# A change to a kernel

A Trainium2 kernel in Tile for eight cores. Each change is traced through the code before it is run; then its result is given, and at the end why.

## The inputs

From the reference program:

~~~python
kernel_name = 'mk_adaln_ffn_d1_seqx_r4_3d3f42'
~~~

The reference program's inputs, by name, type and shape, before any split over the cores:

~~~text
x: bfloat16 [64, 64, 256]
cond_256: bfloat16 [64, 64]
L0_cond_rms_w: bfloat16 [256]
L0_cond_wg_W: bfloat16 [256, 8]
L0_cond_wg_b: bfloat16 [8]
L0_cond_gg_W: bfloat16 [64, 8]
L0_cond_gg_b: bfloat16 [8]
L0_cond_W1: bfloat16 [8, 256, 512]
L0_cond_b1: bfloat16 [8, 512]
L0_cond_W2: bfloat16 [8, 512, 512]
L0_cond_b2: bfloat16 [8, 512]
L0_cond_W3: bfloat16 [8, 512, 256]
L0_cond_b3: bfloat16 [8, 256]
L0_ffn_weight: bfloat16 [256, 256]
L0_ffn_bias: bfloat16 [256]
~~~

## The kernel

This version passes the check below.

~~~python
from concourse import mybir
from concourse.libnrt import PhysicalAddress, get_dma_mask_from_physical, logical_to_physical_core_id
F32 = mybir.dt.float32
BF16 = mybir.dt.bfloat16
FP16 = mybir.dt.float16
U32 = mybir.dt.uint32
I32 = mybir.dt.int32
ACT = mybir.ActivationFunctionType
OP = mybir.AluOpType
AX = mybir.AxisListType
ENG = mybir.EngineType
GROUPS = [list(range(8))]
MAGIC = 1536.0
CAP = 256
def input_shard_spec():
    ax = ("core_a", "core_b", "hbm")
    return {"x": (ax, None, None), "cond_256": (ax, None)}
def kernel(tc, ins, outs):
    nc = tc.nc
    out = outs[0]
    x, cond = ins["x"], ins["cond_256"]
    E = 8
    V, S, T, G, D = nc.vector, nc.scalar, nc.tensor, nc.gpsimd, nc.sync
    with (
        tc.sbuf_pool(name="const", bufs=1) as const,
        tc.sbuf_pool(name="wts", bufs=8) as wts,
        tc.sbuf_pool(name="act", bufs=2) as actp,
        tc.psum_pool(name="pacc", bufs=1) as pacc,
        tc.psum_pool(name="ps", bufs=6) as ps,
    ):
        def ptile(shape, dt, name):
            return ps.tile(shape, dt, name=name, tag="ps")
        xk = const.tile([128, 4, 256], BF16, name="xk")
        wg = const.tile([128, 2, 8], BF16, name="wg")
        rw = const.tile([128, 2], BF16, name="rw")
        condb = const.tile([8, 64], BF16, name="condb")
        gg = const.tile([66, 8], BF16, name="gg")
        b12 = const.tile([16, 512], BF16, name="b12")
        b3b = const.tile([8, 256], BF16, name="b3b")
        fw = const.tile([128, 2, 256], BF16, name="fw")
        fb = const.tile([128, 256], BF16, name="fb")
        W1s = [wts.tile([128, 2, 512], BF16, name="w1") for _ in range(E)]
        W2s = [wts.tile([128, 4, 512], BF16, name="w2") for _ in range(E)]
        W3s = [wts.tile([128, 4, 256], BF16, name="w3") for _ in range(E)]
        def load_expert(e):
            D.dma_start(out=W1s[e][:], in_=ins["L0_cond_W1"][e].rearrange("(p c) m -> p c m", c=2))
            D.dma_start(out=W2s[e][:], in_=ins["L0_cond_W2"][e].rearrange("(p c) m -> p c m", c=4))
            D.dma_start(out=W3s[e][:], in_=ins["L0_cond_W3"][e].rearrange("(p c) m -> p c m", c=4))
        with tc.manual_schedule(engines={ENG.SP}):
            D.dma_start(out=xk[:], in_=x[:, :, :].rearrange("b s h -> (b s) h").rearrange("(p t) h -> p t h", t=4))
            D.dma_start(out=wg[:], in_=ins["L0_cond_wg_W"][:, :].rearrange("(p c) e -> p c e", c=2))
            D.dma_start(out=rw[:], in_=ins["L0_cond_rms_w"][:].rearrange("(p c) -> p c", c=2))
            D.dma_start(out=condb[:], in_=cond[:, :])
            D.dma_start(out=gg[0:64, :], in_=ins["L0_cond_gg_W"][:, :])
            D.dma_start(out=b12[0:8, :], in_=ins["L0_cond_b1"][:, :])
            D.dma_start(out=b12[8:16, :], in_=ins["L0_cond_b2"][:, :])
            load_expert(0)
            D.dma_start(out=b3b[:], in_=ins["L0_cond_b3"][:, :])
            for e in range(1, E):
                load_expert(e)
                if e == 2:
                    D.dma_start(out=fw[:], in_=ins["L0_ffn_weight"][:, :].rearrange("(c p) k -> p c k", p=128))
                    D.dma_start(out=fb[:], in_=ins["L0_ffn_bias"][:].unsqueeze(0).broadcast_to([128, 256]))
        ident = const.tile([128, 128], BF16, name="ident")
        tri = const.tile([128, 128], BF16, name="tri")
        onesb = const.tile([128, 128], BF16, name="onesb")
        ones128 = const.tile([128, 128], F32, name="ones128")
        iot8 = const.tile([128, 4, 8], F32, name="iot8")
        iota512 = const.tile([128, 512], FP16, name="iota512")
        R = const.tile([128, 4, 8, 2], FP16, name="R")
        h2s = [const.tile([128, 4, CAP], BF16, name=f"h2_{i}") for i in range(2)]
        ys = [const.tile([128, 2, 256], BF16, name=f"y_{i}") for i in range(2)]
        eps = const.tile([128, 1], F32, name="eps")
        condT = const.tile([66, 8, 16], BF16, name="condT")
        identf = const.tile([128, 128], F32, name="identf")
        xb = const.tile([128, 4, 256], F32, name="xb")
        one1 = const.tile([1, 1], I32, name="one1")
        magic = const.tile([128, 1], F32, name="magic")
        negm = const.tile([1, 128], FP16, name="negm")
        pwarm = ptile([128, 128], F32, "pwarm")
        def warm(n):
            for _ in range(n):
                T.matmul(pwarm[:], lhsT=onesb[:], rhs=onesb[:], start=True, stop=True, skip_group_check=True)
        with tc.manual_schedule(engines={ENG.Pool, ENG.DVE, ENG.Activation, ENG.PE}):
            S.preload_act_table_set("natural_log_exp_and_others")
            G.memset(ident[:], 0.0)
            G.affine_select(out=ident[:], in_=ident[:], compare_op=OP.not_equal, fill=1.0, base=0,
                            pattern=[[-1, 128]], channel_multiplier=1)
            G.dma_start(out=gg[64:65, :], in_=ins["L0_cond_gg_b"][:].unsqueeze(0))
            G.dma_start(out=gg[65:66, :], in_=ins["L0_cond_wg_b"][:].unsqueeze(0))
            G.memset(tri[:], 0.0)
            G.affine_select(out=tri[:], in_=tri[:], compare_op=OP.is_ge, fill=1.0, base=0,
                            pattern=[[-1, 128]], channel_multiplier=1)
            G.iota(iot8[:], pattern=[[0, 4], [1, 8]], base=0, channel_multiplier=0, allow_small_or_imprecise_dtypes=True)
            G.iota(iota512[:], pattern=[[1, 512]], base=1, channel_multiplier=0, allow_small_or_imprecise_dtypes=True)
            G.iota(R[:, :, :, 0], pattern=[[128, 4], [0, 8]], base=1, channel_multiplier=1, allow_small_or_imprecise_dtypes=True)
            V.memset(onesb[:], 1.0)
            V.memset(one1[:], 1)
            V.memset(eps[:], 1e-6)
            V.memset(magic[:], MAGIC)
            V.memset(negm[:], -MAGIC)
            V.memset(condT[64:66, :, :], 1.0)
            warm(22)
            for t_ in h2s + ys:
                V.memset(t_[:], 0.0)
            V.memset(ones128[:], 1.0)
            V.tensor_scalar(identf[:], ident[:], 1.0 / 127.0, None, op0=OP.mult)
            ssq = const.tile([128, 4], F32, name="ssq")
            junk = const.tile([128, 256], F32, name="junk")
            for t in range(4):
                S.activation(junk[:], xk[:, t, :], ACT.Square, accum_out=ssq[:, t:t + 1])
            pts = [ptile([128, 512], BF16, "pst") for _ in range(2)]
            for c in range(2):
                for t in range(4):
                    T.transpose(pts[c][:, t * 128:(t + 1) * 128], xk[:, t, c::2], ident[:])
            pc = ptile([64, 8], BF16, "pc")
            warm(2)
            wgf = const.tile([128, 2, 8], F32, name="wgf")
            wghl = const.tile([128, 2, 16], BF16, name="wghl")
            V.tensor_tensor(wgf[:], wg[:], rw[:].unsqueeze(2).broadcast_to([128, 2, 8]), op=OP.mult)
            V.tensor_copy(wghl[:, :, 0:8], wgf[:])
            V.tensor_tensor(wghl[:, :, 8:16], wgf[:], wghl[:, :, 0:8], op=OP.subtract)
            xT = const.tile([128, 2, 512], BF16, name="xT")
            for c in range(2):
                V.tensor_copy(xT[:, c, :], pts[c][:])
            rstd = const.tile([128, 4], F32, name="rstd")
            S.activation(rstd[:], ssq[:], ACT.Ln, bias=eps[:], scale=1.0 / 256.0)
            S.activation(rstd[:], rstd[:], ACT.Exp, scale=-0.5)
            pl = ptile([128, 4, 8], F32, "pl")
            for c in range(2):
                for t in range(4):
                    for h in range(2):
                        T.matmul(pl[:, t, :], lhsT=xT[:, c, t * 128:(t + 1) * 128], rhs=wghl[:, c, h * 8:h * 8 + 8],
                                 start=(t == 0 and c == 0 and h == 0), stop=(c == 1 and h == 1), skip_group_check=True)
                if c == 0:
                    warm(1)
                    T.transpose(pc[:], condb[:], ident[0:8, 0:8])
                    V.tensor_copy(condT[0:64, :, :], pc[:].unsqueeze(2).broadcast_to([64, 8, 16]))
            warm(2)
            pg = ptile([128, 8], F32, "pg")
            T.matmul(pg[:], lhsT=condT[:].rearrange("p a b -> p (a b)"), rhs=gg[:], start=True, stop=True)
            gen = const.tile([128, 8], F32, name="gen")
            S.copy(gen[:], pg[:])
            warm(2)
            pbb = ptile([128, 4, 16], BF16, "pbb")
            for c in range(4):
                T.transpose(pbb[:, c, :], b12[:, c::4], ident[0:16, 0:16])
            bb = const.tile([128, 4, 16], F32, name="bb")
            S.copy(bb[:], pbb[:])
            warm(21)
            lg = const.tile([128, 4, 8], F32, name="lg")
            V.tensor_tensor(lg[:], pl[:], rstd[:].unsqueeze(2).broadcast_to([128, 4, 8]), op=OP.mult)
            V.tensor_tensor(lg[:], lg[:], gen[:].unsqueeze(1).broadcast_to([128, 4, 8]), op=OP.add)
            top = const.tile([128, 4, 8], F32, name="top")
            topi = const.tile([128, 4, 8], U32, name="topi")
            for t in range(4):
                V.max(top[:, t, :], lg[:, t, :])
            for t in range(4):
                V.max_index(topi[:, t, :], top[:, t, :], lg[:, t, :])
            topf = const.tile([128, 4, 2], F32, name="topf")
            V.tensor_copy(topf[:], topi[:, :, 0:2])
            m0 = const.tile([128, 4, 8], F32, name="m0")
            m1 = const.tile([128, 4, 8], F32, name="m1")
            V.tensor_tensor(m0[:], iot8[:], topf[:, :, 0:1].broadcast_to([128, 4, 8]), op=OP.is_equal)
            V.tensor_tensor(m1[:], iot8[:], topf[:, :, 1:2].broadcast_to([128, 4, 8]), op=OP.is_equal)
            M = const.tile([128, 4, 8], BF16, name="M")
            V.tensor_tensor(M[:], m0[:], m1[:], op=OP.add)
            pp = ptile([128, 5, 8], F32, "pp")
            T.matmul(pp[:, 0:4, :], lhsT=tri[:], rhs=M[:], start=True, stop=False, skip_group_check=True)
            for k in range(4):
                nb = 4 - k
                T.matmul(pp[:, k + 1:5, :], lhsT=onesb[:], rhs=M[:, k:k + 1, :].broadcast_to([128, nb, 8]),
                         start=False, stop=(k == 3), skip_group_check=True)
            ex = const.tile([128, 4, 8], F32, name="ex")
            V.tensor_tensor(ex[:], top[:], top[:, :, 0:1].broadcast_to([128, 4, 8]), op=OP.subtract)
            S.activation(ex[:], ex[:], ACT.Exp)
            cnt = const.tile([1, 33], I32, name="cnt")
            late = const.tile([128, 4, 8], BF16, name="late")
            gt = const.tile([1, 8], F32, name="gt")
            V.tensor_scalar(cnt[:, 0:8], pp[0:1, 4, :], 1.0, float(CAP), op0=OP.max, op1=OP.min)
            posm = const.tile([128, 4, 8], F32, name="posm")
            V.scalar_tensor_tensor(posm[:], pp[:, 0:4, :], 1.0, M[:], op0=OP.add, op1=OP.mult)
            V.tensor_scalar(late[:], pp[:, 0:4, :], 128.0, None, op0=OP.is_ge)
            warm(8)
            pn = ptile([1, 8], F32, "pn")
            for tt in range(4):
                T.matmul(pn[:], lhsT=onesb[:, 0:1], rhs=late[:, tt, :], start=(tt == 0), stop=(tt == 3))
        why = "counts of a 0/1 mask over 512 tokens, clamped above"
        _, (one_v,) = nc.values_load_multi_w_load_instructions(
            one1[0:1, 0:1], engines=[ENG.PE, ENG.Activation, ENG.DVE], min_val=1, max_val=1,
            skip_runtime_bounds_check_because="a constant")
        def shapes(eng, vals, base, mk):
            regs = [eng.shape_register(base + e) for e in range(E)]
            for h in range(2):
                eng.move_shape(regs[4 * h:4 * h + 4], [mk(v) for v in vals[4 * h:4 * h + 4]])
            return regs
        one = lambda v: [(1, v), (1, one_v), (1, one_v), (1, one_v)]
        back = lambda v: [(-1, v), (1, one_v), (1, one_v), (1, one_v)]
        two = lambda v: [(1, v), (CAP, 2), (1, one_v), (1, one_v)]
        pct = ptile([8, 512], BF16, "pct")
        cwT = const.tile([8, 512], BF16, name="cwT")
        cT = [pacc.tile([128, 512], F32, name=f"cT{hc}") for hc in range(2)]
        P = [None] * E
        xg = [None] * E
        gs = [None] * E
        pt_ = [None] * E
        tws = [None] * E
        def gen_P(e):
            P[e] = actp.tile([128, 4, CAP], BF16, name="P", bufs=3)
            for tt in range(4):
                V.tensor_scalar(P[e][:, tt, :], iota512[:, 0:CAP], posm[:, tt, e:e + 1], None, op0=OP.is_equal)
        def gather(e):
            g = gs[e] = ptile([128, 2, CAP], F32, "g")
            for hc in range(2):
                for tt in range(4):
                    T.matmul(g[:, hc, :].shape_from_register(peA[e]), lhsT=xk[:, tt, hc::2],
                             rhs=P[e][:, tt, :].shape_from_register(peA[e]), start=(tt == 0), stop=(tt == 3))
        def gather_evac(e):
            g = gs[e]
            xg[e] = actp.tile([128, 2, CAP], BF16, name="xg")
            if e == 0:
                S.activation(xg[e][:, 0, :].shape_from_register(acA[e]), g[:, 0, :].shape_from_register(acA[e]), ACT.Copy)
                V.tensor_copy(xg[e][:, 1, :].shape_from_register(dvA[e]), g[:, 1, :].shape_from_register(dvA[e]))
            else:
                S.activation(xg[e][:].shape_from_register(acG[e]), g[:].shape_from_register(acG[e]), ACT.Copy)
        def tokw(e):
            tw = ptile([128, 2, 2], F32, "tw")
            for j in range(2):
                for tt in range(4):
                    T.matmul(tw[:, j, :], lhsT=P[e][:, tt, j * 128:(j + 1) * 128], rhs=R[:, tt, e, :],
                             start=(tt == 0), stop=(tt == 3))
            tws[e] = actp.tile([128, 2, 2], F32, name="tws")
            V.tensor_copy(tws[e][:], tw[:])
        def gen_PT(e):
            pt_[e] = actp.tile([128, 2, 512], BF16, name="ptw", bufs=3)
            V.tensor_scalar(pt_[e][:, 0, :], iota512[:], tws[e][:, 0, 0:1], tws[e][:, 0, 1:2], op0=OP.is_equal, op1=OP.mult)
            V.tensor_scalar(pt_[e][:, 1, ::-1].shape_from_register(dvC[e]), iota512[:, ::-1].shape_from_register(dvC[e]),
                            tws[e][:, 1, 0:1], tws[e][:, 1, 1:2], op0=OP.is_equal, op1=OP.mult)
        def evac_relu(e, dst, src, bias, m):
            if m % 2 == 0:
                S.activation(dst.shape_from_register(acA[e]), src.shape_from_register(acA[e]), ACT.Relu, bias=bias)
            else:
                V.tensor_scalar(dst.shape_from_register(dvA[e]), src.shape_from_register(dvA[e]), bias, 0.0, op0=OP.add, op1=OP.max)
        def l1(e):
            h1 = actp.tile([128, 4, CAP], BF16, name="h1")
            for m in range(4):
                p1 = ptile([128, CAP], F32, "p1")
                for c in range(2):
                    T.matmul(p1[:].shape_from_register(peA[e]), lhsT=W1s[e][:, c, m::4],
                             rhs=xg[e][:, c, :].shape_from_register(peA[e]), start=(c == 0), stop=(c == 1))
                evac_relu(e, h1[:, m, :], p1[:], bb[:, m, e:e + 1], m)
            return h1
        def l2(e, h1):
            h2 = h2s[e % 2]
            for m in range(4):
                p2 = ptile([128, CAP], F32, "p2")
                for c in range(4):
                    T.matmul(p2[:].shape_from_register(peA[e]), lhsT=W2s[e][:, c, m::4],
                             rhs=h1[:, c, :].shape_from_register(peA[e]), start=(c == 0), stop=(c == 3))
                evac_relu(e, h2[:, m, :], p2[:], bb[:, m, 8 + e:9 + e], m)
            return h2
        def l3(e, h2):
            y = ys[e % 2]
            for j in range(2):
                py = ptile([128, 256], F32, "py")
                for c in range(4):
                    o_, r_ = py[:], W3s[e][:, c, :]
                    if j:
                        o_, r_ = o_.shape_from_register(peL[e]), r_.shape_from_register(peL[e])
                    T.matmul(o_, lhsT=h2[:, c, j * 128:(j + 1) * 128], rhs=r_, start=(c == 0), stop=(c == 3))
                if j:
                    V.tensor_copy(y[:, j, :].shape_from_register(dvL[e]), py[:].shape_from_register(dvL[e]))
                else:
                    S.copy(y[:, j, :], py[:])
        def l3_last(e, h2):
            y = ys[e % 2]
            for hc in range(2):
                cs = slice(hc * 128, hc * 128 + 128)
                for j in range(2):
                    py = ptile([128, 128], F32, "py")
                    for c in range(4):
                        T.matmul(py[:], lhsT=h2[:, c, j * 128:(j + 1) * 128], rhs=W3s[e][:, c, cs], start=(c == 0), stop=(c == 3))
                    (V.tensor_copy if j else S.copy)(y[:, j, cs], py[:])
        def combine_half(e, hc):
            y = ys[e % 2]
            for j in range(2):
                o_ = cT[hc][:, ::-1] if j else cT[hc][:]
                reg = (peC1 if j else peC0)[e]
                T.matmul(o_.shape_from_register(reg), lhsT=y[:, j, hc * 128:(hc + 1) * 128],
                         rhs=(pt_[e][:, j, ::-1] if j else pt_[e][:, j, :]).shape_from_register(reg), start=False,
                         stop=(e == E - 1 and j == 1), skip_group_check=True)
        def combine(e):
            for hc in range(2):
                combine_half(e, hc)
        fabs = const.tile([128, 2], F32, name="fabs")
        wsc = const.tile([128, 1], F32, name="wsc")
        thr = const.tile([128, 2], F32, name="thr")
        qpos = const.tile([128, 2, 256], BF16, name="qpos")
        qw = const.tile([128, 2, 256], BF16, name="qw")
        qwT = const.tile([128, 2, 256], FP16, name="qwT")
        csum = const.tile([1, 256], FP16, name="csum")
        ones16 = const.tile([128, 1], FP16, name="ones16")
        def ffn_w(e):
            if e == 1:
                V.memset(ones16[:], 1.0)
            if e in (1, 2):
                V.tensor_reduce(fabs[:, e - 1:e], fw[:, e - 1, :], AX.X, OP.add, apply_absolute_value=True)
            if e == 3:
                pw = ptile([128, 2], F32, "pw")
                T.matmul(pw[:], lhsT=ones128[:], rhs=fabs[:], start=True, stop=True)
                V.tensor_reduce(wsc[:], pw[:], AX.X, OP.add)
                V.tensor_scalar(wsc[:], wsc[:], 1.0 / 65536.0, None, op0=OP.mult)
                V.tensor_scalar(thr[:, 0:1], wsc[:], 0.5, None, op0=OP.mult)
                V.tensor_scalar(thr[:, 1:2], wsc[:], -0.5, None, op0=OP.mult)
                V.tensor_scalar(qpos[:], fw[:], thr[:, 1:2], None, op0=OP.is_lt)
            if e in (4, 5):
                V.scalar_tensor_tensor(qw[:, e - 4, :], fw[:, e - 4, :], thr[:, 0:1], qpos[:, e - 4, :], op0=OP.is_gt, op1=OP.subtract)
            if e == 6:
                for c in range(2):
                    pq = ptile([128, 256], BF16, "pq")
                    for oc in range(2):
                        T.transpose(pq[:, oc * 128:(oc + 1) * 128], qw[:, oc, c * 128:(c + 1) * 128], ident[:])
                    S.copy(qwT[:, c, :], pq[:])
            if e == 7:
                pcs = ptile([1, 256], F32, "pcs")
                for c in range(2):
                    T.matmul(pcs[:], lhsT=ones16[:], rhs=qwT[:, c, :], start=(c == 0), stop=(c == 1))
                S.copy(csum[:], pcs[:])
        am = const.tile([128, 2], F32, name="am")
        den = const.tile([128, 4], F32, name="den")
        pw2 = const.tile([128, 4, 2], F32, name="pw2")
        cwbf = const.tile([128, 4, 8], BF16, name="cwbf")
        with tc.manual_schedule(engines={ENG.DVE, ENG.Activation, ENG.PE}):
            _, n_e = nc.values_load_multi_w_load_instructions(
                cnt[0:1, 0:8], engines=[ENG.PE, ENG.Activation, ENG.DVE], min_val=1, max_val=CAP, skip_runtime_bounds_check_because=why)
            peA = shapes(T, n_e, 0, one)
            gen_P(0)
            V.tensor_reduce(cnt[:, 8:9], pp[0:1, 4, :], AX.X, OP.max)
            V.tensor_scalar(gt[:], pp[0:1, 4, :], 128.0, None, op0=OP.is_gt)
            V.tensor_scalar(cnt[:, 17:25], pn[:], 1.0, None, op0=OP.max)
            V.tensor_scalar(cnt[:, 25:33], pn[:], -1.0, 512.0, op0=OP.mult, op1=OP.add)
            V.tensor_scalar(cnt[:, 9:17], gt[:], 255.0, 1.0, op0=OP.mult, op1=OP.add)
            warm(8)
            gather(0)
            _, vals = nc.values_load_multi_w_load_instructions(
                cnt[0:1, 8:33], engines=[ENG.PE, ENG.Activation, ENG.DVE, ENG.Pool, ENG.SP], min_val=1, max_val=512,
                skip_runtime_bounds_check_because=why)
            most = vals[0]
            acA = shapes(S, n_e, 0, one)
            dvA = shapes(V, n_e, 0, one)
            gather_evac(0)
            acG = shapes(S, n_e, 8, two)
            dvL = shapes(V, vals[1:9], 8, one)
            dvC = shapes(V, vals[9:17], 16, back)
            peL = shapes(T, vals[1:9], 8, one)
            peC1 = shapes(T, vals[9:17], 24, back)
            peC0 = shapes(T, vals[17:25], 16, one)
            gen_P(1)
            h1 = l1(0)
            gather(1)
            gather_evac(1)
            V.tensor_reduce(den[:], ex[:], AX.X, OP.add)
            V.reciprocal(den[:], den[:])
            V.tensor_tensor(pw2[:], ex[:, :, 0:2], den[:].unsqueeze(2).broadcast_to([128, 4, 2]), op=OP.mult)
            V.tensor_tensor(m0[:], m0[:], pw2[:, :, 0:1].broadcast_to([128, 4, 8]), op=OP.mult)
            V.tensor_tensor(m1[:], m1[:], pw2[:, :, 1:2].broadcast_to([128, 4, 8]), op=OP.mult)
            h2 = l2(0, h1)
            V.tensor_tensor(R[:, :, :, 1], m0[:], m1[:], op=OP.add)
            V.tensor_tensor(cwbf[:], m0[:], m1[:], op=OP.add)
            gen_P(2)
            l3(0, h2)
            tokw(0)
            tokw(1)
            for e in range(1, E):
                h1 = l1(e)
                if e == 1:
                    gen_PT(0)
                    for t in range(4):
                        T.transpose(pct[:, t * 128:(t + 1) * 128], cwbf[:, t, :], ident[:])
                    S.copy(cwT[:], pct[:])
                if e + 1 < E:
                    gather(e + 1)
                    gather_evac(e + 1)
                h2 = l2(e, h1)
                if e == 1:
                    gen_PT(1)
                if e + 1 < E:
                    tokw(e + 1)
                if e + 2 < E:
                    gen_P(e + 2)
                if e == 1:
                    for hc in range(2):
                        T.matmul(cT[hc][:], lhsT=b3b[:, hc * 128:(hc + 1) * 128], rhs=cwT[:], start=True, stop=False, skip_group_check=True)
                ffn_w(e)
                combine(e - 1)
                if e + 1 < E:
                    gen_PT(e + 1)
                    l3(e, h2)
                else:
                    l3_last(e, h2)
            for hc in range(2):
                combine_half(E - 1, hc)
                V.tensor_reduce(am[:, hc:hc + 1], cT[hc][:], AX.X, OP.max, apply_absolute_value=True)
        G.tensor_tensor(xb[:], xk[:], fb[:].unsqueeze(1).broadcast_to([128, 4, 256]), op=OP.add)
        amx = const.tile([128, 1], F32, name="amx")
        ga = const.tile([128, 8], F32, name="ga")
        isc = const.tile([128, 1], F32, name="isc")
        inv = const.tile([128, 1], F32, name="inv")
        sc = const.tile([128, 1], F32, name="sc")
        q1 = [[const.tile([128, 256], FP16, name=f"q1_{c}{h}") for h in range(2)] for c in range(2)]
        q1c = [[const.tile([128, 256], FP16, name=f"q1c_{c}{h}") for h in range(2)] for c in range(2)]
        o = [const.tile([128, 256], BF16, name=f"o{t}") for t in range(4)]
        osc = const.tile([128, 256], F32, name="osc")
        every = const.tile([128, 4, 8, 256], BF16, name="every")
        with tc.manual_schedule(engines={ENG.PE, ENG.DVE, ENG.Activation}):
            pmx = ptile([128, 2, 128], F32, "pmx")
            for hc in range(2):
                T.matmul(pmx[:, hc, :], lhsT=am[:, hc:hc + 1].broadcast_to([128, 128]), rhs=identf[:], start=True, stop=True)
            V.tensor_reduce(amx[:], pmx[:], AX.XY, OP.max)
            po = [ptile([128, 256], F32, "po") for _ in range(4)]
            for t in range(4):
                T.matmul(po[t][:], lhsT=negm[:], rhs=csum[:], start=True, stop=False)
            pwarm2 = ptile([128, 128], F32, "pwarm2")
            for _ in range(30):
                T.matmul(pwarm2[:], lhsT=onesb[:], rhs=onesb[:], start=True, stop=True, skip_group_check=True)
        with tc.collective(replica_groups=GROUPS, shared_outs=[ga[:]], sems=1) as cc:
            (recv,) = cc.sems
            inc = cc.remote_dma_broadcast_einops(ga[:], amx[:], remote_sem=recv, repeat="R p f -> S p (R f)")
            cc.wait_inc(recv, inc, acquire=[ga[:]])
        with tc.manual_schedule(engines={ENG.PE, ENG.DVE, ENG.Activation, ENG.Pool}):
            V.tensor_reduce(isc[:], ga[:], AX.X, OP.max)
            V.reciprocal(inv[:], isc[:])
            for h in range(2):
                hs = slice(h * 256, h * 256 + 256)
                V.tensor_scalar(q1[0][h][:], cT[0][:, hs], inv[:], MAGIC, op0=OP.mult, op1=OP.add)
                S.activation(q1[1][h][:], cT[1][:, hs], ACT.Identity, bias=magic[:], scale=inv[:])
                for c in range(2):
                    V.tensor_scalar(q1c[c][h][:], q1[c][h][:], MAGIC - 128.0, MAGIC + 127.0, op0=OP.max, op1=OP.min)
            V.tensor_tensor(sc[:], isc[:], wsc[:], op=OP.mult)
            for t in range(4):
                for c in range(2):
                    T.matmul(po[t][:], lhsT=q1c[c][t // 2][:, (t % 2) * 128:(t % 2 + 1) * 128], rhs=qwT[:, c, :],
                             start=False, stop=(c == 1))
            for t in (0, 1, 3):
                V.scalar_tensor_tensor(o[t][:], po[t][:], sc[:], xb[:, t, :], op0=OP.mult, op1=OP.add)
            S.activation(osc[:], po[2][:], ACT.Copy, scale=sc[:])
            G.tensor_tensor(o[2][:], osc[:], xb[:, 2, :], op=OP.add)
        rows = out[:, :, :].rearrange("b s h -> (b s h)").rearrange("(r p t f) -> t p r f", r=8, p=128, t=4)
        with tc.collective(replica_groups=GROUPS, shared_outs=[every[:]], sems=6) as cc:
            for arm in tc.SwitchCoreId([ENG.Pool, ENG.SP], n=256):
                rank = arm.logical % 8
                phys = [logical_to_physical_core_id(arm.logical % 128 - rank + r, arm.node_id_4, trn_type="TRN2") for r in range(8)]
                masks = [get_dma_mask_from_physical(p, phys[0]) for p in phys]
                count = [bin(m).count("1") for m in masks]
                if rank:
                    to = PhysicalAddress.from_phys(phys[0])
                    for t in range(4):
                        cc.remote_dma(every[:, t, rank, :], o[t][:], remote_sem=cc.sems[t if rank >= 4 else 4 + t // 2],
                                      pid=to.pnc, routing_id=to.rid, dma_engine_mask=masks[rank])
                else:
                    cc.wait_entry_barrier(synchronizes=[every[:]])
                    for t in range(4):
                        cc.wait_inc(cc.sems[t], sum(count[4:]), acquire=[every[:, t, 4:8, :]])
                    for h in range(2):
                        cc.wait_inc(cc.sems[4 + h], 2 * sum(count[1:4]), acquire=[every[:, 2 * h + k, 1:4, :] for k in range(2)])
                    def own(t):
                        D.dma_start(out=rows[t][:, 0, :], in_=o[t][:])
                    def put(t, lo, hi):
                        D.dma_start(out=rows[t][:, lo:hi, :], in_=every[:, t, lo:hi, :])
                    own(0)
                    own(1)
                    put(0, 1, 4)
                    put(1, 1, 4)
                    put(0, 4, 8)
                    own(2)
                    own(3)
                    put(2, 1, 4)
                    put(3, 1, 4)
                    for t in range(1, 4):
                        put(t, 4, 8)
~~~

## The check

Each version is built for the chip and then run in the instruction-level simulator with its race detector on. The run must end, and the outputs must be finite and agree with the reference within bounds. A version can fail by a data race, a semaphore race, a deadlock, NaN or inf, wrong values, a read of memory that it has not written, or a refusal by the build. The simulator fills memory that was never written with NaN and refuses most reads of bytes that still belong to an earlier tile. Tile gives a tile its slot at its first write; tiles of one tag take their slots in the order in which the code first writes them, while other ready work may be reordered; a deadlock over slots is found when the kernel is built.

## Change 1, to the kernel above

~~~diff
--- before.py
+++ after.py
@@ -177,6 +177,7 @@
             cnt = const.tile([1, 33], I32, name="cnt")
             late = const.tile([128, 4, 8], BF16, name="late")
             gt = const.tile([1, 8], F32, name="gt")
+            raw = const.tile([1, 8], I32, name="raw")
             V.tensor_scalar(cnt[:, 0:8], pp[0:1, 4, :], 1.0, float(CAP), op0=OP.max, op1=OP.min)
             posm = const.tile([128, 4, 8], F32, name="posm")
             V.scalar_tensor_tensor(posm[:], pp[:, 0:4, :], 1.0, M[:], op0=OP.add, op1=OP.mult)
@@ -205,9 +206,10 @@
         gs = [None] * E
         pt_ = [None] * E
         tws = [None] * E
-        def gen_P(e):
-            P[e] = actp.tile([128, 4, CAP], BF16, name="P", bufs=3)
-            for tt in range(4):
+        def gen_P(e, *tts):
+            if not tts or tts[0] == 0:
+                P[e] = actp.tile([128, 4, CAP], BF16, name="P", bufs=3)
+            for tt in tts or range(4):
                 V.tensor_scalar(P[e][:, tt, :], iota512[:, 0:CAP], posm[:, tt, e:e + 1], None, op0=OP.is_equal)
         def gather(e):
             g = gs[e] = ptile([128, 2, CAP], F32, "g")
@@ -241,7 +243,7 @@
                 S.activation(dst.shape_from_register(acA[e]), src.shape_from_register(acA[e]), ACT.Relu, bias=bias)
             else:
                 V.tensor_scalar(dst.shape_from_register(dvA[e]), src.shape_from_register(dvA[e]), bias, 0.0, op0=OP.add, op1=OP.max)
-        def l1(e):
+        def l1(e, mid=None):
             h1 = actp.tile([128, 4, CAP], BF16, name="h1")
             for m in range(4):
                 p1 = ptile([128, CAP], F32, "p1")
@@ -249,6 +251,8 @@
                     T.matmul(p1[:].shape_from_register(peA[e]), lhsT=W1s[e][:, c, m::4],
                              rhs=xg[e][:, c, :].shape_from_register(peA[e]), start=(c == 0), stop=(c == 1))
                 evac_relu(e, h1[:, m, :], p1[:], bb[:, m, e:e + 1], m)
+                if mid and m == 1:
+                    mid()
             return h1
         def l2(e, h1):
             h2 = h2s[e % 2]
@@ -327,6 +331,46 @@
                     T.matmul(pcs[:], lhsT=ones16[:], rhs=qwT[:, c, :], start=(c == 0), stop=(c == 1))
                 S.copy(csum[:], pcs[:])
         am = const.tile([128, 2], F32, name="am")
+        Po = const.tile([128, 4, 256], BF16, name="Po")
+        xo = const.tile([128, 2, 256], BF16, name="xo")
+        two_ = const.tile([128, 2, 2], F32, name="two_")
+        pto = const.tile([128, 2, 512], BF16, name="pto")
+        ho = [const.tile([128, 4, 256], BF16, name=f"ho{i}") for i in range(2)]
+        yo = const.tile([128, 2, 256], BF16, name="yo")
+        def overflow():
+            pf = ptile([128, 2, 256], F32, "pf")
+            with tc.If(most > CAP):
+                _, n_all = nc.values_load_multi_w_load_instructions(
+                    raw[0:1, :], engines=[ENG.PE, ENG.Activation, ENG.DVE, ENG.Pool, ENG.SP], min_val=0, max_val=512,
+                    skip_runtime_bounds_check_because=why)
+                for e in range(E):
+                    with tc.If(n_all[e] > CAP):
+                        for tt in range(4):
+                            V.tensor_scalar(Po[:, tt, :], iota512[:, 256:512], posm[:, tt, e:e + 1], None, op0=OP.is_equal)
+                        for hc in range(2):
+                            for tt in range(4):
+                                T.matmul(pf[:, hc, :], lhsT=xk[:, tt, hc::2], rhs=Po[:, tt, :], start=(tt == 0), stop=(tt == 3))
+                        S.copy(xo[:], pf[:])
+                        for j in range(2):
+                            for tt in range(4):
+                                T.matmul(pf[:, j, 0:2], lhsT=Po[:, tt, j * 128:(j + 1) * 128], rhs=R[:, tt, e, :],
+                                         start=(tt == 0), stop=(tt == 3))
+                        V.tensor_copy(two_[:], pf[:, :, 0:2])
+                        for j in range(2):
+                            V.tensor_scalar(pto[:, j, :], iota512[:], two_[:, j, 0:1], two_[:, j, 1:2], op0=OP.is_equal, op1=OP.mult)
+                        for src, dst, nk, W, off in ((xo, ho[0], 2, W1s[e], e), (ho[0], ho[1], 4, W2s[e], 8 + e)):
+                            for m in range(4):
+                                for c in range(nk):
+                                    T.matmul(pf[:, m % 2, :], lhsT=W[:, c, m::4], rhs=src[:, c, :], start=(c == 0), stop=(c == nk - 1))
+                                S.activation(dst[:, m, :], pf[:, m % 2, :], ACT.Relu, bias=bb[:, m, off:off + 1])
+                        for j in range(2):
+                            for c in range(4):
+                                T.matmul(pf[:, j, :], lhsT=ho[1][:, c, j * 128:(j + 1) * 128], rhs=W3s[e][:, c, :], start=(c == 0), stop=(c == 3))
+                            S.copy(yo[:, j, :], pf[:, j, :])
+                        for hc in range(2):
+                            for j in range(2):
+                                T.matmul(cT[hc][:], lhsT=yo[:, j, hc * 128:(hc + 1) * 128], rhs=pto[:, j, :],
+                                         start=False, stop=True, skip_group_check=True)
         den = const.tile([128, 4], F32, name="den")
         pw2 = const.tile([128, 4, 2], F32, name="pw2")
         cwbf = const.tile([128, 4, 8], BF16, name="cwbf")
@@ -334,31 +378,33 @@
             _, n_e = nc.values_load_multi_w_load_instructions(
                 cnt[0:1, 0:8], engines=[ENG.PE, ENG.Activation, ENG.DVE], min_val=1, max_val=CAP, skip_runtime_bounds_check_because=why)
             peA = shapes(T, n_e, 0, one)
+            acA = shapes(S, n_e, 0, one)
             gen_P(0)
+            V.tensor_copy(raw[:], pp[0:1, 4, :])
             V.tensor_reduce(cnt[:, 8:9], pp[0:1, 4, :], AX.X, OP.max)
             V.tensor_scalar(gt[:], pp[0:1, 4, :], 128.0, None, op0=OP.is_gt)
             V.tensor_scalar(cnt[:, 17:25], pn[:], 1.0, None, op0=OP.max)
             V.tensor_scalar(cnt[:, 25:33], pn[:], -1.0, 512.0, op0=OP.mult, op1=OP.add)
             V.tensor_scalar(cnt[:, 9:17], gt[:], 255.0, 1.0, op0=OP.mult, op1=OP.add)
+            dvA = shapes(V, n_e, 0, one)
             warm(8)
             gather(0)
+            gen_P(1, 0)
+            gather_evac(0)
             _, vals = nc.values_load_multi_w_load_instructions(
                 cnt[0:1, 8:33], engines=[ENG.PE, ENG.Activation, ENG.DVE, ENG.Pool, ENG.SP], min_val=1, max_val=512,
                 skip_runtime_bounds_check_because=why)
             most = vals[0]
-            acA = shapes(S, n_e, 0, one)
-            dvA = shapes(V, n_e, 0, one)
-            gather_evac(0)
+            warm(6)
+            gen_P(1, 1, 2)
+            h1 = l1(0, mid=lambda: gen_P(1, 3))
+            peL = shapes(T, vals[1:9], 8, one)
             acG = shapes(S, n_e, 8, two)
             dvL = shapes(V, vals[1:9], 8, one)
-            dvC = shapes(V, vals[9:17], 16, back)
-            peL = shapes(T, vals[1:9], 8, one)
-            peC1 = shapes(T, vals[9:17], 24, back)
-            peC0 = shapes(T, vals[17:25], 16, one)
-            gen_P(1)
-            h1 = l1(0)
             gather(1)
             gather_evac(1)
+            peC1 = shapes(T, vals[9:17], 24, back)
+            dvC = shapes(V, vals[9:17], 16, back)
             V.tensor_reduce(den[:], ex[:], AX.X, OP.add)
             V.reciprocal(den[:], den[:])
             V.tensor_tensor(pw2[:], ex[:, :, 0:2], den[:].unsqueeze(2).broadcast_to([128, 4, 2]), op=OP.mult)
@@ -368,6 +414,7 @@
             V.tensor_tensor(R[:, :, :, 1], m0[:], m1[:], op=OP.add)
             V.tensor_tensor(cwbf[:], m0[:], m1[:], op=OP.add)
             gen_P(2)
+            peC0 = shapes(T, vals[17:25], 16, one)
             l3(0, h2)
             tokw(0)
             tokw(1)
@@ -396,8 +443,9 @@
                 if e + 1 < E:
                     gen_PT(e + 1)
                     l3(e, h2)
-                else:
-                    l3_last(e, h2)
+        overflow()
+        with tc.manual_schedule(engines={ENG.DVE, ENG.Activation, ENG.PE}):
+            l3_last(E - 1, h2)
             for hc in range(2):
                 combine_half(E - 1, hc)
                 V.tensor_reduce(am[:, hc:hc + 1], cT[hc][:], AX.X, OP.max, apply_absolute_value=True)
@@ -407,10 +455,10 @@
         isc = const.tile([128, 1], F32, name="isc")
         inv = const.tile([128, 1], F32, name="inv")
         sc = const.tile([128, 1], F32, name="sc")
-        q1 = [[const.tile([128, 256], FP16, name=f"q1_{c}{h}") for h in range(2)] for c in range(2)]
-        q1c = [[const.tile([128, 256], FP16, name=f"q1c_{c}{h}") for h in range(2)] for c in range(2)]
+        spans = (slice(0, 128), slice(128, 256), slice(256, 512))
+        q1 = [[const.tile([128, 256], FP16, name=f"q1_{c}{h}") for h in range(3)] for c in range(2)]
+        q1c = [[const.tile([128, 256], FP16, name=f"q1c_{c}{h}") for h in range(3)] for c in range(2)]
         o = [const.tile([128, 256], BF16, name=f"o{t}") for t in range(4)]
-        osc = const.tile([128, 256], F32, name="osc")
         every = const.tile([128, 4, 8, 256], BF16, name="every")
         with tc.manual_schedule(engines={ENG.PE, ENG.DVE, ENG.Activation}):
             pmx = ptile([128, 2, 128], F32, "pmx")
@@ -430,23 +478,36 @@
         with tc.manual_schedule(engines={ENG.PE, ENG.DVE, ENG.Activation, ENG.Pool}):
             V.tensor_reduce(isc[:], ga[:], AX.X, OP.max)
             V.reciprocal(inv[:], isc[:])
-            for h in range(2):
-                hs = slice(h * 256, h * 256 + 256)
-                V.tensor_scalar(q1[0][h][:], cT[0][:, hs], inv[:], MAGIC, op0=OP.mult, op1=OP.add)
-                S.activation(q1[1][h][:], cT[1][:, hs], ACT.Identity, bias=magic[:], scale=inv[:])
+            V.tensor_tensor(sc[:], isc[:], wsc[:], op=OP.mult)
+            def quant(h):
+                w = spans[h].stop - spans[h].start
+                V.tensor_scalar(q1[0][h][:, 0:w], cT[0][:, spans[h]], inv[:], MAGIC, op0=OP.mult, op1=OP.add)
+                S.activation(q1[1][h][:, 0:w], cT[1][:, spans[h]], ACT.Identity, bias=magic[:], scale=inv[:])
+            def clamp(h):
+                w = spans[h].stop - spans[h].start
                 for c in range(2):
-                    V.tensor_scalar(q1c[c][h][:], q1[c][h][:], MAGIC - 128.0, MAGIC + 127.0, op0=OP.max, op1=OP.min)
-            V.tensor_tensor(sc[:], isc[:], wsc[:], op=OP.mult)
-            for t in range(4):
+                    V.tensor_scalar(q1c[c][h][:, 0:w], q1[c][h][:, 0:w], MAGIC - 128.0, MAGIC + 127.0, op0=OP.max, op1=OP.min)
+            def ffn(t):
+                h, off = (t, 0) if t < 2 else (2, (t - 2) * 128)
                 for c in range(2):
-                    T.matmul(po[t][:], lhsT=q1c[c][t // 2][:, (t % 2) * 128:(t % 2 + 1) * 128], rhs=qwT[:, c, :],
-                             start=False, stop=(c == 1))
-            for t in (0, 1, 3):
+                    T.matmul(po[t][:], lhsT=q1c[c][h][:, off:off + 128], rhs=qwT[:, c, :], start=False, stop=(c == 1))
+            def store(t):
                 V.scalar_tensor_tensor(o[t][:], po[t][:], sc[:], xb[:, t, :], op0=OP.mult, op1=OP.add)
-            S.activation(osc[:], po[2][:], ACT.Copy, scale=sc[:])
-            G.tensor_tensor(o[2][:], osc[:], xb[:, 2, :], op=OP.add)
+            quant(0)
+            quant(1)
+            clamp(0)
+            ffn(0)
+            clamp(1)
+            ffn(1)
+            store(0)
+            quant(2)
+            clamp(2)
+            ffn(2)
+            ffn(3)
+            for t in range(1, 4):
+                store(t)
         rows = out[:, :, :].rearrange("b s h -> (b s h)").rearrange("(r p t f) -> t p r f", r=8, p=128, t=4)
-        with tc.collective(replica_groups=GROUPS, shared_outs=[every[:]], sems=6) as cc:
+        with tc.collective(replica_groups=GROUPS, shared_outs=[every[:]], sems=8) as cc:
             for arm in tc.SwitchCoreId([ENG.Pool, ENG.SP], n=256):
                 rank = arm.logical % 8
                 phys = [logical_to_physical_core_id(arm.logical % 128 - rank + r, arm.node_id_4, trn_type="TRN2") for r in range(8)]
@@ -455,26 +516,26 @@
                 if rank:
                     to = PhysicalAddress.from_phys(phys[0])
                     for t in range(4):
-                        cc.remote_dma(every[:, t, rank, :], o[t][:], remote_sem=cc.sems[t if rank >= 4 else 4 + t // 2],
+                        cc.remote_dma(every[:, t, rank, :], o[t][:], remote_sem=cc.sems[t if rank >= 4 else 4 + t],
                                       pid=to.pnc, routing_id=to.rid, dma_engine_mask=masks[rank])
                 else:
                     cc.wait_entry_barrier(synchronizes=[every[:]])
                     for t in range(4):
                         cc.wait_inc(cc.sems[t], sum(count[4:]), acquire=[every[:, t, 4:8, :]])
-                    for h in range(2):
-                        cc.wait_inc(cc.sems[4 + h], 2 * sum(count[1:4]), acquire=[every[:, 2 * h + k, 1:4, :] for k in range(2)])
+                    for t in range(4):
+                        cc.wait_inc(cc.sems[4 + t], sum(count[1:4]), acquire=[every[:, t, 1:4, :]])
                     def own(t):
                         D.dma_start(out=rows[t][:, 0, :], in_=o[t][:])
                     def put(t, lo, hi):
                         D.dma_start(out=rows[t][:, lo:hi, :], in_=every[:, t, lo:hi, :])
                     own(0)
+                    put(0, 1, 4)
                     own(1)
-                    put(0, 1, 4)
                     put(1, 1, 4)
                     put(0, 4, 8)
                     own(2)
+                    put(2, 1, 4)
                     own(3)
-                    put(2, 1, 4)
                     put(3, 1, 4)
                     for t in range(1, 4):
                         put(t, 4, 8)
~~~

### Trace

1. Hunks in order.
 - New tile `raw` [1,8] I32 in `const`.
 - `gen_P(e, *tts)` can write `P[e]` in slices.
 - `l1` gets a `mid` callback after m == 1.
 - New `const` tiles `Po`, `xo`, `two_`, `pto`, `ho`, `yo`, and `overflow()` with one `ps` tile `pf`, nested `tc.If`, and accumulation into `cT`.
 - In the main schedule, `acA`, `dvA`, the 25-value load, `peL`, `peC1`, `dvC`, `peC0`, `gen_P(1)` and `gather_evac(0)` move, and `warm(6)` is new.
 - `l3_last` moves behind `overflow()` into a second manual schedule.
 - Quantisation is cut into three spans, and `osc` and the Pool add for `o[2]` go.
 - The last collective has 8 semaphores, one per t for ranks 1..3. Store order changes.

2. Is every slice of `P[1]` written once, into one tile? `gen_P(1, 0)` has tts = (0,), so the tile is made and slice 0 is written. `gen_P(1, 1, 2)` has tts[0] = 1, so no new tile is made and slices 1 and 2 are written. The lambda calls `gen_P(1, 3)`. With no tts, `tts or range(4)` gives 0..3 and a fresh tile. `gather(1)` comes after `l1(0)` has returned, so all four slices precede it in the code. P has 3 buffers: e = 0, 1, 2 take them. `gen_P(3)` is written at e = 1, after `tokw(0)`, the last reader of `P[0]`.

3. Is each shape-register list bound before its first use?
 - `peA` and `acA` follow the `n_e` load; `dvA` comes before `warm(8)`. `gather(0)` uses `peA`; `gather_evac(0)` with e == 0 uses `acA` and `dvA`; `l1(0)` uses all three.
 - `acG` is made before `gather_evac(1)`.
 - `peL` and `dvL` precede `l3(0, h2)`. `dvC` precedes `gen_PT(0)`.
 - `peC1` and `peC0` precede `combine(0)`, which is called at e = 1.
 
 The bases are unchanged: PE 0, 8, 16, 24; Activation 0, 8; DVE 0, 8, 16. No move overwrites a list in use. All lists built from `vals` follow its load.

4. Are the loaded counts ready? `cnt[:, 8:9]`, `9:17`, `17:25` and `25:33` are written by DVE before `gather(0)`, and the load `cnt[0:1, 8:33]` comes later. Index 0 is the maximum, 1..8 come from `gt`, 9..16 from `pn`, 17..24 from 512 − `pn`. Columns 8, 9:17, 17:25 and 25:33 match those. No list is shifted.

5. Do PSUM slots run out with the longer life of `pwarm`? `pacc` takes 2 banks and `ps` takes 6, so 8 in all. At `gather(0)` the live `ps` tiles are `pwarm`, possibly `pp` and `pn`, and `g`: four. `pp`'s last reader is on DVE before `gather(0)` (the new `raw` copy is among those readers). `warm(6)` ends `pwarm` before the first `p1`. `g` is released by the evacuation, which does not wait for any later tile. PE waits on no slot whose reader stands behind PE work that is itself waiting.

6. `pf` is [128,2,256] F32 = 2048 bytes, one bank. Its first write is inside the nested `If`, after the e = 7 work, when `pcs`, `p2` and the others have their readers already issued. `pmx`, four `po` and `pwarm2` later make 6 of 6, and `pf` has no reader left by then. The slot count closes.

7. Is the `If` condition known on every engine? `most = vals[0]` is loaded for PE, Activation, DVE, Pool and SP, and so are the `n_all` values. `raw` is written by `V.tensor_copy(raw[:], pp[0:1, 4, :])` unconditionally. Row 4 of `pp` gets `onesb` times M[k] for k = 0..3, the full count, an integer at most 512, so I32 is exact.

8. Body of the branch, if taken. `Po` compares `posm` with `iota512[:, 256:512]`, values 257..512. The gather writes hc = 0 with start at tt = 0, finishes, then hc = 1. The Trainium skill's PSUM page says `first_mm` clears bits of the whole bank but not data, so the finished half keeps its values. `two_` reads `pf[:, :, 0:2]` after both j. In the layers, m = 2 rewrites half 0 after m = 0's Relu; m = 1 is written while m = 0 may be read in the same bank. Could that collide? Semaphores are generated per bank for two engines on one tensor, and this code is an ordinary Tile region. Shapes: `W1s[e][:, c, m::4]` is [128,128], `xo[:, c, :]` is [128,256]. `yo` and `pto` halves match `cT` at 512 columns. Each operand is written before its read.

9. Does the extra accumulation harm `cT`? The matmuls have `start=False`, on the bits set by the `b3b` matmul at e = 1; `stop` has no hardware effect and `skip_group_check` is given. Later `combine_half(7, ...)` also adds. Other tiles sit in other banks, so nothing clears those bits. If the branch is skipped, the sum is the old one. With it taken, tokens beyond 256 are added, as the full computation asks.

10. The split schedule: at e = 7 the loop does `l1`, `l2`, `ffn_w(7)`, `combine(6)`. `h2` is then `h2s[1]`, and `l3_last(E - 1, h2)` uses the same index. `ho` and `yo` are separate from `h2s` and `ys`, so the branch does not disturb them. `pt_[7]` was made at e = 6 and no later `ptw` takes its slot.

11. Space: the branch tiles add about 10 KiB per partition and the extra q tiles 2 KiB. Weights are 64 KiB, `every` 16 KiB, and the rest some tens of KiB, far from 208 KiB.

12. Quantisation. Widths are 128, 128, 256. `quant` and `clamp` write `0:w` and read `0:w`. `ffn(0)` reads h = 0, `ffn(1)` reads h = 1, `ffn(2)` columns 0:128 and `ffn(3)` columns 128:256 of h = 2. No unwritten column is read. DVE order is quant 0, quant 1, clamp 0, clamp 1, store 0, quant 2, clamp 2, stores 1..3. Store 0 waits on `ffn(0)`, which needs only clamp 0. No cycle. `sc` is computed before any store. `o[2]` now has one PSUM input, one SBUF tensor and a [128,1] scalar, legal on VectorE.

13. Last collective. Ranks 4..7 send piece t to semaphore t; rank 0 waits for `sum(count[4:])`. Ranks 1..3 send piece t to 4 + t, one DMA each; the wait is `sum(count[1:4])`. The former factor 2 covered two pieces per semaphore and goes with that sharing. Index 7 fits `sems=8`. Acquires cover `every[:, t, 4:8]` and `every[:, t, 1:4]` for all t, and the puts read exactly those. Each semaphore has one wait for its full total, so no partial arrival of another piece can satisfy it.

14. Store order: 4 own, 4 puts of 1..3, and puts of 4..7 for t = 0 and t = 1, 2, 3. Twelve disjoint row regions, all written once.

15. Weighing. No fault emerged. The riskiest new access is `pf` first written inside a nested conditional, together with the `cT` adds there; the five-engine load of `most` and the per-bank dependencies close it. What stays open is the builder's treatment of a tile first written in a conditional and of the registers, which the printed lines do not show. The forecast is a pass.

Verdict before the run: it passes the check (chance of passing: 83 in 100).

### Result

The version passed the check.

## Why change 1 passed

A near version deadlocked:

~~~text
concourse.bass_interp.DeadlockException: Deadlock detected!
Tile ptw_1342 (needed by I-1292, BassTileConditionalBlock from kernel.py::335) is waiting for a slot of tag 'ptw' (without tag= or offset=, a tile's tag is its name) of pool 'act' (bufs=3); only 1 of that tag's slots is held (by ptw_1228), but this control-flow block can't start until as many are free as its body uses.
If the tiles on a line above must be live at the same time, raise bufs= for their tag or give some of them another tag.
Core 0, ins I-2035, InstMatmult from kernel.py::286 deadlocked waiting for instruction I-1575, InstMatmult from kernel.py::373 to start in instruction I-2035
[cut]
~~~

From that version to this one:

~~~diff
--- before.py
+++ after.py
@@ -332,5 +332,12 @@
                 S.copy(csum[:], pcs[:])
         am = const.tile([128, 2], F32, name="am")
+        Po = const.tile([128, 4, 256], BF16, name="Po")
+        xo = const.tile([128, 2, 256], BF16, name="xo")
+        two_ = const.tile([128, 2, 2], F32, name="two_")
+        pto = const.tile([128, 2, 512], BF16, name="pto")
+        ho = [const.tile([128, 4, 256], BF16, name=f"ho{i}") for i in range(2)]
+        yo = const.tile([128, 2, 256], BF16, name="yo")
         def overflow():
+            pf = ptile([128, 2, 256], F32, "pf")
             with tc.If(most > CAP):
                 _, n_all = nc.values_load_multi_w_load_instructions(
@@ -339,38 +346,26 @@
                 for e in range(E):
                     with tc.If(n_all[e] > CAP):
-                        Po = actp.tile([128, 4, 256], BF16, name="P", bufs=3)
                         for tt in range(4):
                             V.tensor_scalar(Po[:, tt, :], iota512[:, 256:512], posm[:, tt, e:e + 1], None, op0=OP.is_equal)
-                        g = ptile([128, 2, 256], F32, "g")
                         for hc in range(2):
                             for tt in range(4):
-                                T.matmul(g[:, hc, :], lhsT=xk[:, tt, hc::2], rhs=Po[:, tt, :], start=(tt == 0), stop=(tt == 3))
-                        xo = actp.tile([128, 2, 256], BF16, name="xg")
-                        S.copy(xo[:], g[:])
-                        tw = ptile([128, 2, 2], F32, "tw")
+                                T.matmul(pf[:, hc, :], lhsT=xk[:, tt, hc::2], rhs=Po[:, tt, :], start=(tt == 0), stop=(tt == 3))
+                        S.copy(xo[:], pf[:])
                         for j in range(2):
                             for tt in range(4):
-                                T.matmul(tw[:, j, :], lhsT=Po[:, tt, j * 128:(j + 1) * 128], rhs=R[:, tt, e, :],
+                                T.matmul(pf[:, j, 0:2], lhsT=Po[:, tt, j * 128:(j + 1) * 128], rhs=R[:, tt, e, :],
                                          start=(tt == 0), stop=(tt == 3))
-                        two_ = actp.tile([128, 2, 2], F32, name="tws")
-                        V.tensor_copy(two_[:], tw[:])
-                        pto = actp.tile([128, 2, 512], BF16, name="ptw", bufs=3)
+                        V.tensor_copy(two_[:], pf[:, :, 0:2])
                         for j in range(2):
                             V.tensor_scalar(pto[:, j, :], iota512[:], two_[:, j, 0:1], two_[:, j, 1:2], op0=OP.is_equal, op1=OP.mult)
-                        src = xo
-                        for nk, W, off, tag in ((2, W1s[e], e, "h1"), (4, W2s[e], 8 + e, "h2o")):
-                            dst = actp.tile([128, 4, 256], BF16, name=tag)
+                        for src, dst, nk, W, off in ((xo, ho[0], 2, W1s[e], e), (ho[0], ho[1], 4, W2s[e], 8 + e)):
                             for m in range(4):
-                                p = ptile([128, 256], F32, "p1")
                                 for c in range(nk):
-                                    T.matmul(p[:], lhsT=W[:, c, m::4], rhs=src[:, c, :], start=(c == 0), stop=(c == nk - 1))
-                                S.activation(dst[:, m, :], p[:], ACT.Relu, bias=bb[:, m, off:off + 1])
-                            src = dst
-                        yo = actp.tile([128, 2, 256], BF16, name="yo")
+                                    T.matmul(pf[:, m % 2, :], lhsT=W[:, c, m::4], rhs=src[:, c, :], start=(c == 0), stop=(c == nk - 1))
+                                S.activation(dst[:, m, :], pf[:, m % 2, :], ACT.Relu, bias=bb[:, m, off:off + 1])
                         for j in range(2):
-                            py = ptile([128, 256], F32, "py")
                             for c in range(4):
-                                T.matmul(py[:], lhsT=src[:, c, j * 128:(j + 1) * 128], rhs=W3s[e][:, c, :], start=(c == 0), stop=(c == 3))
-                            S.copy(yo[:, j, :], py[:])
+                                T.matmul(pf[:, j, :], lhsT=ho[1][:, c, j * 128:(j + 1) * 128], rhs=W3s[e][:, c, :], start=(c == 0), stop=(c == 3))
+                            S.copy(yo[:, j, :], pf[:, j, :])
                         for hc in range(2):
                             for j in range(2):
@@ -446,11 +441,10 @@
                 ffn_w(e)
                 combine(e - 1)
-                if e == E - 1:
-                    overflow()
                 if e + 1 < E:
                     gen_PT(e + 1)
                     l3(e, h2)
-                else:
-                    l3_last(e, h2)
+        overflow()
+        with tc.manual_schedule(engines={ENG.DVE, ENG.Activation, ENG.PE}):
+            l3_last(E - 1, h2)
             for hc in range(2):
                 combine_half(E - 1, hc)
~~~

The riskiest place is the slot demand of the `tc.If` block in `overflow()`, while `pt_[7]` is still waiting for its reader. The near version made `pto` inside the block as `actp.tile(..., name="ptw", bufs=3)`, once per expert.

The message states the rule: "this control-flow block can't start until as many are free as its body uses." It also reports that only one of the three slots is held, by `ptw_1228`. Two free slots were therefore too few; the exact demand is not printed.

`ptw_1228` is likely `pt_[7]`. It is made by `gen_PT(7)` at e = 6 and read by `combine_half(E - 1, hc)`, which stands after the block. The block waits for that slot, and the slot's last reader waits behind the block.

In this version `pto = const.tile(...)` takes the demand on `ptw` away. `Po`, `xo`, `two_`, `ho` and `yo` likewise leave the rotating tags. One `pf` replaces the PSUM tiles of the branch, so the body needs one `ps` slot, at a point where the e = 7 tiles already have their readers in the code.

Moving `overflow()` behind the loop still leaves it ahead of `combine_half(7, ...)`. The move alone therefore likely frees nothing; that split is not run separately.

On a chip. No chip run of this version is shown, and a pass in the simulator leaves that open.

The trace in hindsight. Step 6 counts the PSUM slots: `pf` asks for one bank, and `pmx`, four `po` and `pwarm2` later make six. Step 10 adds that `pt_[7]` was made at e = 6 and that "no later `ptw` takes its slot". Together they cover the slots, but neither states that a conditional block must find the slots of all the tiles first written in it free before it starts. Step 15 names a `pf` risk and leaves the builder's treatment open; the pass settles that the build accepts a tile first written inside a nested conditional. Its closing lines, the load of `most` and the bank dependencies, do not answer the slot question. Step 11 recounts correctly: 10,256 bytes of branch tiles and 64 KiB of weights. Whether any expert exceeded 256 tokens, so that the body's values were exercised, is not shown.

To carry over. When a runtime `tc.If` is added among rotating tiles, count, for each tag, the slots that the tiles first written anywhere in its body use against those free at its start, and look for a held tile whose last reader stands after the block.
